# A change to a kernel

A Trainium2 kernel in raw Bass for eight cores. Each change is traced through the code before it is run; then its result is given, and at the end why.

## The inputs

The reference program's inputs, by name, type and shape, before any split over the cores:

~~~text
x: float32 [8, 256, 256]
ctx_1024: float32 [8, 77, 256]
g_xattn: float32 [2]
g_ffn: float32 [2]
L0_xattn_Wq: float32 [256, 256]
L0_xattn_Wk: float32 [256, 256]
L0_xattn_Wv: float32 [256, 256]
L0_xattn_Wo: float32 [256, 256]
L0_ffn_w1: float32 [1024, 256]
L0_ffn_b1: float32 [1024]
L0_ffn_w2: float32 [256, 1024]
L0_ffn_b2: float32 [256]
L1_xattn_W_q: float32 [256, 256]
L1_xattn_W_kv: float32 [256, 512]
L1_xattn_W_proj: float32 [256, 256]
L1_ffn_router_w: float32 [8, 256]
L1_ffn_router_b: float32 [8]
L1_ffn_expert_w: float32 [8, 256, 256]
L1_ffn_expert_b: float32 [8, 256]
~~~

## The kernel

This version passes the check below. Parts that the changes do not touch are left out, as marked.

~~~python
from contextlib import ExitStack
import concourse.bass as bass
from concourse import mybir
import numpy as np
F32 = mybir.dt.float32
F16 = mybir.dt.float16
BF16 = mybir.dt.bfloat16
ALU = mybir.AluOpType
ACT = mybir.ActivationFunctionType
AX = mybir.AxisListType
CORES = 8
P = 128
S, D = 256, 256
T, C = S // P, D // P
KEYS = 77
H, HD = 16, 16
F = 1024
FC = F // P
E = 8
HALF = 512
STRIPES = 4
STRIPE = P // STRIPES
# ... lines 23 to 25 left out
HK = H * KEYS
PC = -(-HK // P)
VH = 3
VW = HD + 1
FIRST_HEAD = [min(P * c // KEYS, H - VH) for c in range(PC)]
# ... lines 31 to 36 stand in the diff
XCLIP = EPS * EPS
HCLIP = EPS * EPS ** 0.5
IDENT, KMASK, VMASK, RANK = 0, P, P + 2 * 8, P + 2 * 8 + PC * VH
CTX = RANK + E
WK0 = CTX + C * KEYS
PACK_A = WK0 + C * D
class Attention:
    def __init__(self, sb, sem, layer, t, banks, x_in, before=None):
        n = f"a{layer}t{t}_"
        self.layer, self.t, self.banks, self.x_in = layer, t, banks, x_in
        self.score_bank = (2, 3, 0, 1) if t == 0 else (0, 1, 2, 3)
# ... lines 48 to 51 left out
        self.centred = sb(n + "centred", [P, D])
        self.xT = sb(n + "xT", [P, C, P])
# ... lines 54 to 60 stand in the diff
        self.x_out = sb(n + "x_out", [P, D])
        n = f"a{t}_"
        self.s_stats = before.s_stats if before else sem(n + "stats_steps")
        self.s_rstd = before.s_rstd if before else sem(n + "rstd_ready")
        self.s_xT_psum = before.s_xT_psum if before else sem(n + "xT_psum")
        self.s_xT = before.s_xT if before else sem(n + "xT_ready")
        self.s_q_psum = before.s_q_psum if before else sem(n + "q_psum")
        self.s_qT = before.s_qT if before else sem(n + "qT_ready")
        self.s_scores = before.s_scores if before else sem(n + "scores_psum")
        self.s_max = before.s_max if before else sem(n + "max_ready")
# ... lines 71 to 78 stand in the diff
        self.s_headsT = before.s_headsT if before else sem(n + "headsT_ready")
        self.s_out_psum = before.s_out_psum if before else sem(n + "out_psum")
        self.s_x_out = before.s_x_out if before else sem(n + "x_out_ready")
    def nth(self, n, steps=1):
        return self.layer * steps + n
    def bank(self, g):
        return self.banks[self.score_bank[g]]
class FeedForward:
    def __init__(self, sb, sem, t, banks):
        n = f"f{t}_"
        self.t, self.banks = t, banks
# ... lines 90 to 94 left out
        self.absmax = sb(n + "absmax", [P, 1])
# ... lines 96 to 101 stand in the diff
        self.sumsq = sb(n + "sumsq", [P, 2])
# ... lines 103 to 115 left out
        self.s_xm = sem(n + "xm_ready")
# ... lines 117 to 123 stand in the diff
        self.s_undo = sem(n + "undo_steps")
# ... lines 125 to 134 left out
        self.t, self.banks, self.spare = t, banks, spare
# ... lines 136 to 140 left out
        self.xT = sb(n + "xT", [P, C, P])
# ... lines 142 to 159 left out
        self.s_router = sem(n + "router_psum")
# ... lines 161 to 170 left out
def flamingo_kernel(nc, x, pack_a, wq0, wv0, wo0, w1, w2, layer1, experts, g_xattn, g_ffn, b1, b2,
                    router_w, router_b, expert_b, out):
    ctx = ExitStack()
    with ctx:
        def sb(n, shape, dt=F32):
            return ctx.enter_context(nc.sbuf_tensor(n, shape, dt))
        def sem(n):
            return ctx.enter_context(nc.semaphore(n))
        psum = [ctx.enter_context(nc.psum_tensor(f"bank{t}", [P, STRIPES, HALF], F32)) for t in range(T)]
        banks = [[psum[t][:, i, :] for i in range(STRIPES)] for t in range(T)]
        x_in = [sb(f"x_in{t}", [P, D]) for t in range(T)]
        first = sb("first", [P, PACK_A])
        ident = first[:, IDENT:IDENT + P]
        key_mask = [first[:, KMASK + 8 * n:KMASK + 8 * (n + 1)] for n in range(2)]
        value_mask = first[:, VMASK:VMASK + PC * VH]
# ... lines 186 to 194 left out
        wo = [wo0_sb, layer1_sb[:, 3, :, :]]
# ... lines 196 to 202 stand in the diff
        eb_sb = sb("eb_sb", [E, D])
        ones = sb("ones", [P, P])
        warm = sb("warm", [P, 64], BF16)
        pick = sb("pick", [KEYS, 3 * KEYS], F16)
        v_parts = sb("v_parts", [KEYS, 2, D], F16)
        minus_half = sb("minus_half", [P, 1])
        minus_magic = sb("minus_magic", [P, 1])
        seen = sb("seen", [P, 1])
# ... lines 211 to 217 stand in the diff
        w12_t = sb("w12_t", [P, 2, FC * D], BF16)
        w1t = w12_t[:, 0, :].rearrange("p (c f) -> p c f", c=C)
        w2t = w12_t[:, 1, :].rearrange("p (f d) -> p f d", f=FC)
        ew_high = sb("ew_high", [P, C, E, D], F16)
        ew_low = sb("ew_low", [P, C, E, D], F16)
        A0 = [Attention(sb, sem, 0, t, banks[t], x_in[t]) for t in range(T)]
        all_scores = [psum[t][:, :, 0:C * SK].rearrange("p g (o n) -> p g o n", o=C) for t in range(T)]
        FF = [FeedForward(sb, sem, t, banks[t]) for t in range(T)]
        A1 = [Attention(sb, sem, 1, t, banks[t], FF[t].x_out, A0[t]) for t in range(T)]
        EX = [Experts(sb, sem, t, banks[t], banks[0][2 + t]) for t in range(T)]
        s_x = [sem(f"x_loaded{t}") for t in range(T)]
        (s_first, s_wq0, s_wv0, s_wo0, s_w1, s_w2, s_layer1, s_ew0, s_ew1, s_gates_in, s_small) = (
# ... lines 230 to 236 stand in the diff
        s_k = [sem(f"k_blocks_ready{n}") for n in range(2)]
        s_v_psum = [sem(f"v_rows_psum{n}") for n in range(2)]
        s_v = [sem(f"v_blocks_ready{n}") for n in range(2)]
        s_v_ones = sem("v_ones_ready")
# ... lines 241 to 243 left out
        s_v_high = [sem(f"v_high{n}") for n in range(2)]
        s_v_low = [sem(f"v_low{n}") for n in range(2)]
        s_abs = [sem(f"abs_summed{n + 1}") for n in range(2)]
        s_abs_psum = [sem(f"abs_psum{n + 1}") for n in range(2)]
        s_mean = [sem(f"weight_mean_steps{n + 1}") for n in range(2)]
# ... lines 249 to 251 left out
        s_v1_copy = sem("values1_copied")
# ... lines 253 to 256 left out
        PIECES = abs_sum.shape[2]
# ... lines 258 to 262 left out
        def _(sp):
            sp.dma_start(x_in[0][:, :], x[0:P, :]).then_inc(s_x[0], 16)
            sp.dma_start(first[:, :], pack_a).then_inc(s_first, 16)
            sp.dma_start(x_in[1][:, :], x[P:S, :]).then_inc(s_x[1], 16)
            sp.dma_start(wq0_sb[:, :, :].rearrange("p c n -> p (c n)"), wq0).then_inc(s_wq0, 16)
            sp.dma_start(wv0_sb[:, :, :].rearrange("p c n -> p (c n)"), wv0).then_inc(s_wv0, 16)
            sp.dma_start(w12[:, 0, :], w1).then_inc(s_w1, 16)
            sp.dma_start(gates[:, 0:2], g_xattn.partition_broadcast(P)).then_inc(s_gates_in, 16)
            sp.dma_start(gates[:, 2:4], g_ffn.partition_broadcast(P)).then_inc(s_gates_in, 16)
# ... lines 272 to 278 stand in the diff
            sp.dma_start(eb_sb[:, :], expert_b).then_inc(s_small, 16)
            for c, done in enumerate((s_ew0, s_ew1)):
                sp.dma_start(ew[:, c, :, :].rearrange("p e n -> p (e n)"), experts[c]).then_inc(done, 16)
            for t in range(T):
                sp.wait_ge(EX[t].s_acc, E + 1)
                sp.dma_start(out[t * P:(t + 1) * P, :], EX[t].acc[0][:, :]).then_inc(EX[t].s_out, 16)
# ... lines 285 to 287 left out
        def _(pe):
            def keys(n, dst):
                pe.wait_ge((s_first, s_layer1)[n], 16)
                for o in range(C):
                    for k in range(C):
                        mm = pe.matmul(dst[o], wk[n][:, k, o * P:(o + 1) * P], ctx1[:, k, :],
                                       start=(k == 0), stop=(k == C - 1))
                    mm.then_inc(s_k_psum[n], 1)
            def values(n, dst):
                pe.wait_ge((s_wv0, s_layer1)[n], 16)
# ... lines 298 to 312 stand in the diff
                    mm = pe.transpose(dst[:, c * P:(c + 1) * P], src[:, c * P:(c + 1) * P], ident)
                mm.then_inc(done, 1)
            def query_turn(a):
                pe.wait_ge(a.s_stats, a.nth(3, 4))
                turn(a.centred, a.banks[0], a.s_xT_psum)
            def query(a):
                pe.wait_ge((s_wq0, s_layer1)[a.layer], 16)
                pe.wait_ge(a.s_xT, a.nth(1))
                for o in range(C):
                    for k in range(C):
                        mm = pe.matmul(a.banks[1][:, o * P:(o + 1) * P], wq[a.layer][:, k, o * P:(o + 1) * P],
                                       a.xT[:, k, :], start=(k == 0), stop=(k == C - 1))
                mm.then_inc(a.s_q_psum, 1)
            def scores(a):
# ... lines 327 to 335 stand in the diff
                        pe.matmul(all_scores[a.t][:, g, o, :], a.qT[rows, o, :],
                                  k_blocks[a.layer][rows, o, :, :].rearrange("p h k -> p (h k)"),
                                  start=True, stop=True, tile_position=(g * STRIPE, 0)).then_inc(a.s_scores, 1)
            def probs_turn(a):
                for b in range(3):
                    chunks = range(4 * b, min(4 * b + 4, PC))
                    last_row = min(P * (chunks[-1] + 1), HK) - 1
                    pe.wait_ge(s_fixed, 6)
                    pe.wait_ge(a.s_shifted, a.nth(C, C))
                    pe.wait_ge(a.s_probs, a.nth(last_row // OK + 1, C))
# ... lines 346 to 367 stand in the diff
            def attn_out(a):
                pe.wait_ge((s_wo0, s_layer1)[a.layer], 16)
                pe.wait_ge(a.s_headsT, a.nth(1))
                for c in range(C):
                    mm = pe.matmul(a.bank(1)[:, 0:D], a.headsT[:, c, :], wo[a.layer][:, c, :],
                                   start=(c == 0), stop=(c == C - 1))
                mm.then_inc(a.s_out_psum, 1)
# ... lines 375 to 392 stand in the diff
                    for n in range(4):
                        at = half * HALF + n * P
                        mm = pe.transpose(f.banks[half][:, n * P:(n + 1) * P], f.hm[:, at:at + P], ident)
                    mm.then_inc(f.s_hmT_psum, 1)
            def ff_out(f):
                pe.wait_ge(s_tern[1], PIECES)
                for c in range(FC):
# ... lines 400 to 403 left out
                    mm = pe.matmul(f.banks[2][:, 0:D], f.hqT[:, c, :], w2t[:, c, :], start=(c == 0), stop=(c == FC - 1))
                mm.then_inc(f.s_y_psum, 1)
            def expert_turn(e):
# ... lines 407 to 417 stand in the diff
            def bias(e):
                pe.wait_ge(e.s_mixT, 1)
                pe.wait_ge(s_small, SMALL)
                pe.matmul(e.banks[1][:, 0:D], e.mixT[:, :], eb_sb[:, :], start=True, stop=True).then_inc(e.s_bias_psum, 1)
            def expert_pair(e, g):
# ... lines 423 to 426 left out
                dst = e.pair_bank(g)
                for n, (xs, ws) in enumerate(((e.xT_high, ew_high), (e.xT_high, ew_low), (e.xT_low, ew_high))):
# ... lines 429 to 435 left out
                    for c in range(C):
                        mm = pe.matmul(dst[:, :], xs[:, c, :], ws[:, c, 2 * g:2 * g + 2, :].rearrange("p e o -> p (e o)"),
                                       start=(n == 0 and c == 0), stop=(n == 2 and c == C - 1))
                mm.then_inc(e.s_pair, 1)
            def keep_warm(n, bank):
                for _ in range(n):
                    pe.matmul(bank[0:64, :], warm[:, :], warm[:, :].unsqueeze(1).to_broadcast([P, HALF // 64, 64]),
                              start=True, stop=True)
            pe.wait_ge(s_fixed, 1)
            keep_warm(13, banks[1][1])
            pe.wait_ge(s_first, 16)
            query_turn(A0[0])
            keys(0, [banks[1][2 + o][:, 0:KEYS] for o in range(C)])
            query(A0[0])
            keep_warm(1, banks[1][1])
            query_turn(A0[1])
            keep_warm(1, banks[1][1])
# ... lines 453 to 470 stand in the diff
            attn_out(A0[1])
# ... lines 472 to 480 stand in the diff
            keep_warm(1, banks[1][3])
# ... lines 482 to 488 stand in the diff
            query_turn(A1[0])
            ff_out(FF[1])
            query(A1[0])
            keep_warm(3, banks[1][3])
            scores(A1[0])
            query_turn(A1[1])
            query(A1[1])
# ... lines 496 to 508 stand in the diff
            heads_turn(A1[1])
            router(EX[0])
            attn_out(A1[1])
            expert_pair(EX[0], 0)
# ... lines 513 to 519 left out
            expert_pair(EX[1], 0)
            expert_pair(EX[1], 1)
            mix_turn(EX[1])
            expert_pair(EX[1], 2)
            keep_warm(1, banks[0][0])
            bias(EX[1])
            expert_pair(EX[1], 3)
        @block.scalar
        def _(act):
            def copy(dst, src, **more):
                return nc.scalar.activation(dst, src, ACT.Copy, **more)
            def turned(a):
                act.wait_ge(a.s_xT_psum, a.nth(1))
                copy(a.xT[:, :, :].rearrange("p c s -> p (c s)"), a.banks[0][:, 0:D]).then_inc(a.s_xT, 1)
# ... lines 534 to 541 left out
            def picks():
                act.wait_ge(s_first, 16)
                for n in range(3):
                    copy(pick[:, n * KEYS:(n + 1) * KEYS], ident[0:KEYS, 0:KEYS]).then_inc(s_pick, 1)
# ... lines 546 to 548 left out
            def soft(a, g):
                if g == 0:
                    act.wait_ge(a.s_rstd, a.nth(1))
# ... lines 552 to 562 stand in the diff
            def value_high(n, src):
                act.wait_ge(s_v_nat[n], 1)
                copy(v_parts[:, 0, :], src[0:KEYS, 0:D]).then_inc(s_v_high[n], 1)
# ... lines 566 to 570 left out
            def ternary(n, i):
                act.wait_ge(s_fixed, 4)
                act.wait_ge(s_round[n], i + 1)
                nc.scalar.activation(piece(w12_t, n, i), piece(w12_r, n, i), ACT.Sign,
                                     bias=minus_magic[:, 0:1]).then_inc(s_tern[n], 1)
# ... lines 576 to 592 stand in the diff
                nc.scalar.activation(w12[:, 0, f.t * F + half * HALF:f.t * F + (half + 1) * HALF], f.hid[:, at], ACT.Square,
                                     accum_out=f.sumsq[:, half:half + 1]).then_inc(f.s_gel, 1)
            def hidden_turned(f):
                act.wait_ge(f.s_hmT_psum, 1)
                copy(f.hqT[:, 0:4, :].rearrange("p c s -> p (c s)"), f.banks[0][:, :], bias=-MAGIC).then_inc(f.s_hqT_act, 1)
# ... lines 598 to 622 left out
            gate_tanh()
# ... lines 624 to 656 stand in the diff
            expert_high(1)
            gelu(FF[1], 0)
# ... lines 659 to 665 stand in the diff
            query(A1[0])
# ... lines 667 to 669 left out
            query(A1[1])
# ... lines 671 to 684 stand in the diff
            router(EX[0])
# ... lines 686 to 692 left out
        def _(dve):
# ... lines 694 to 700 left out
            def key_blocks(src):
                for o in range(C):
# ... lines 703 to 713 stand in the diff
            def norm(a):
                statistics(a.x_in[:, :], a, a.nth(0, 4))
                V.tensor_scalar(a.centred[:, :], a.x_in[:, :], a.mean_var[:, 0:1], None, ALU.subtract).then_inc(a.s_stats, 1)
                V.tensor_scalar(a.var_eps[:, :], a.mean_var[:, 1:2], EPS, None, ALU.add).then_inc(a.s_stats, 1)
# ... lines 718 to 723 left out
            def row_max(a, o):
                dve.wait_ge(a.s_scores, a.nth(C * STRIPES, C * STRIPES))
                V.tensor_reduce(a.row_max[:, 8 * o:8 * (o + 1)].rearrange("p (g h) -> p g h", h=SH), got(a, o),
                                AX.X, ALU.max).then_inc(a.s_max, 1)
            def shift(a, o):
                dve.wait_ge(a.s_max, a.nth(o + 1, C))
# ... lines 730 to 738 stand in the diff
                V.reciprocal(a.den_inv[:, :], got[:, :, HD]).then_inc(a.s_heads, 1)
                dve.wait_ge(a.s_heads, a.nth(1, 2))
                V.tensor_tensor(a.heads[:, :].rearrange("p (h d) -> p h d", h=H), got[:, :, 0:HD],
                                a.den_inv[:, :].unsqueeze(2).to_broadcast([P, H, HD]), ALU.mult).then_inc(a.s_heads, 1)
            def attn_out(a):
                dve.wait_ge(a.s_out_psum, a.nth(1))
# ... lines 745 to 747 left out
            def weight_mean(n, src):
                dve.wait_ge(s_abs_psum[n], 1)
                at = slice(n, n + 1)
                V.tensor_reduce(w_sum[:, at], src, AX.X, ALU.add).then_inc(s_mean[n], 1)
                dve.wait_ge(s_mean[n], 1)
                V.tensor_scalar(w_mean[:, at], w_sum[:, at], 1.0 / (F * D), EPS, ALU.mult, ALU.max).then_inc(s_mean[n], 1)
                dve.wait_ge(s_mean[n], 2)
                V.reciprocal(w_inv[:, at], w_mean[:, at]).then_inc(s_mean[n], 1)
                if n == 0:
                    V.tensor_copy(w_deq[:, at], w_mean[:, at]).then_inc(s_mean[n], 1)
                else:
                    dve.wait_ge(s_gate, 1)
                    V.tensor_scalar(w_deq[:, at], w_mean[:, at], gates[:, 2:3], None, ALU.mult).then_inc(s_mean[n], 1)
# ... lines 761 to 765 left out
            def ff_step(f):
# ... lines 767 to 771 left out
                V.reciprocal(f.step_inv[:, :], f.step[:, :]).then_inc(f.s_scale, 1)
            def ff_round(f):
                dve.wait_ge(f.s_scale, 3)
                V.tensor_scalar(f.xm[:, :], f.centred[:, :], f.step_inv[:, 0:1], MAGIC, ALU.mult, ALU.add).then_inc(f.s_xm, 1)
            def ff_undo(f):
                dve.wait_ge(s_mean[0], 4)
# ... lines 778 to 791 stand in the diff
                                apply_absolute_value=True).then_inc(f.s_hscale, 1)
            def hidden_step(f, half):
                dve.wait_ge(f.s_hscale, half * 2 + 1)
                if half == 0:
                    V.tensor_scalar(f.hstep[:, 0:1], f.hmax[:, 0:1], HCLIP, 1.0 / LEVELS, ALU.max, ALU.mult).then_inc(f.s_hscale, 1)
# ... lines 797 to 801 left out
            def hidden_round(f):
                dve.wait_ge(f.s_hscale, 5)
                for half in range(2):
                    at = slice(half * HALF, (half + 1) * HALF)
                    V.tensor_scalar(f.hm[:, at], f.hid[:, at], f.hstep_inv[:, 0:1], MAGIC, ALU.mult, ALU.add).then_inc(f.s_hm, 1)
            def hidden_norm(f):
                dve.wait_ge(f.s_gel, 4)
                V.tensor_scalar(f.hsum[:, :], f.sumsq[:, 0:1], f.sumsq[:, 1:2], F * EPS, ALU.add, ALU.add).then_inc(f.s_hsum, 1)
            def hidden_undo(f):
# ... lines 811 to 817 stand in the diff
                dve.wait_ge(f.s_hmT_psum, 2)
                V.tensor_scalar(f.hqT[:, 4:8, :].rearrange("p c s -> p (c s)"), f.banks[1][:, :], -MAGIC, None,
# ... lines 820 to 826 stand in the diff
            def expert_stats(e):
                dve.wait_ge(A1[e.t].s_x_out, A1[e.t].nth(1))
                statistics(A1[e.t].x_out[:, :], e)
                V.tensor_scalar(e.var_eps[:, :], e.mean_var[:, 1:2], EPS, None, ALU.add).then_inc(e.s_stats, 1)
# ... lines 831 to 858 left out
            def add_expert(e, n):
# ... lines 860 to 865 left out
                before = e.acc[(step - 1) % 2] if step else A1[e.t].x_out
# ... lines 867 to 879 left out
            dve.wait_ge(s_first, 16)
# ... lines 881 to 884 left out
            row_max(A0[0], 0)
# ... lines 886 to 907 stand in the diff
            ff_step(FF[0])
            attn_out(A0[1])
            ff_round(FF[0])
# ... lines 911 to 918 stand in the diff
            hidden_step(FF[0], 0)
# ... lines 920 to 929 stand in the diff
            hidden_max(FF[1], 1)
# ... lines 931 to 944 left out
            shift(A1[0], 0)
# ... lines 946 to 956 stand in the diff
            heads(A1[1])
# ... lines 958 to 985 left out
        def _(pool):
# ... lines 987 to 1010 left out
            def weight_round(n, i):
                pool.wait_ge(s_mean[n], 3)
                G.tensor_scalar(piece(w12_r, n, i), piece(w12, n, i), w_inv[:, n:n + 1], MAGIC, ALU.mult,
                                ALU.add).then_inc(s_round[n], 1)
            def key_blocks():
                pool.wait_ge(s_pair_mask, 2)
                pool.wait_ge(s_k1_copy, 1)
# ... lines 1018 to 1026 stand in the diff
                root(a.rstd, a.var_eps, a.s_stats, a.nth(4, 4), a.s_rstd)
            gate_b2()
# ... lines 1029 to 1042 left out
            root(FF[0].hnorm, FF[0].hsum, FF[0].s_hsum, 1, FF[0].s_norm)
            key_blocks()
# ... lines 1045 to 1051 stand in the diff
            expert_low(2)
            expert_scale(3)
# ... lines 1054 to 1071 left out
        for row in range(P):
            cst[row, KMASK + 8 * n + row // HD] = SCALES[n]
    for c in range(PC):
        for row in range(P):
# ... lines 1076 to 1097 left out
    for core in range(CORES):
# ... lines 1099 to 1108 left out
~~~

## The check

Each version is built for the chip and then run in the instruction-level simulator with its race detector on. The run must end, and the outputs must be finite and agree with the reference within bounds. A version can fail by a data race, a semaphore race, a deadlock, NaN or inf, wrong values, a read of memory that it has not written, or a refusal by the build. The simulator fills memory that was never written with NaN and refuses most reads of bytes that still belong to an earlier tile. The race detector takes semaphore waits and drains, with what follows from them, as order. Queue order serves between TensorE's matmuls and transposes, except in the row-tile case below; on another engine it does not order a compute instruction's write after an earlier compute instruction's read, whatever the distance. It also counts as data races, when nothing orders them, two engines on one PSUM bank and 32-partition quadrant, reads included; two matmuls from different row tiles of one tiling mode into one bank and quadrant; and two Pool instructions in which different Q7 cores both read or both write the same 16 partitions, the cores being counted from each operand's start partition. A wait on an engine's compute instruction covers its earlier compute instructions. Most reads of SBUF or PSUM bytes last written under another tensor's name are refused, padding included.

## Change 1, to the kernel above

~~~diff
--- before.py
+++ after.py
@@ -31,6 +31,7 @@
 EPS = 1e-5
 MAGIC = 12582912.0
 WSCALE = 1024.0
+PSCALE = 16384.0
 WARM_UP = 8
 SCALES = (HD ** -0.5, 1.0 / HD ** -0.5)
 LEVELS = 127.0
@@ -54,7 +55,7 @@
         self.qT = sb(n + "qT", [P, C, P])
         self.row_max = sb(n + "row_max", [P, H])
         self.probs = before.probs if before else sb(n + "probs", [P, PC * P])
-        self.probsT = before.probsT if before else sb(n + "probsT", [P, PC, P])
+        self.probsT = before.probsT if before else sb(n + "probsT", [P, 2, PC, P], F16)
         self.den_inv = sb(n + "den_inv", [P, H])
         self.heads = sb(n + "heads", [P, D])
         self.headsT = sb(n + "headsT", [P, C, P])
@@ -71,8 +72,8 @@
         self.s_shifted = before.s_shifted if before else sem(n + "shifted_ready")
         self.s_probs = before.s_probs if before else sem(n + "probs_ready")
         self.s_probsT_psum = before.s_probsT_psum if before else sem(n + "probsT_psum")
-        self.s_probsT_act = before.s_probsT_act if before else sem(n + "probsT_by_act")
-        self.s_probsT_dve = before.s_probsT_dve if before else sem(n + "probsT_by_dve")
+        self.s_probsT_high = before.s_probsT_high if before else sem(n + "probsT_high_ready")
+        self.s_probsT_low = before.s_probsT_low if before else sem(n + "probsT_low_ready")
         self.s_heads_psum = before.s_heads_psum if before else sem(n + "heads_psum")
         self.s_heads = before.s_heads if before else sem(n + "heads_steps")
         self.s_headsT_psum = before.s_headsT_psum if before else sem(n + "headsT_psum")
@@ -96,6 +97,7 @@
         self.step = sb(n + "step", [P, 1])
         self.step_inv = sb(n + "step_inv", [P, 1])
         self.undo = sb(n + "undo", [P, 2])
+        self.undo_invT = sb(n + "undo_invT", [STRIPE + 1, P])
         self.xm = sb(n + "xm", [P, D])
         self.xqT = sb(n + "xqT", [P, C, P], BF16)
         self.hid = sb(n + "hid", [P, F])
@@ -117,7 +119,6 @@
         self.s_xmT_psum = sem(n + "xmT_psum")
         self.s_xqT = sem(n + "xqT_ready")
         self.s_h_psum = sem(n + "h_psum")
-        self.s_hid = sem(n + "hid_ready")
         self.s_gel = sem(n + "gelus_and_squares")
         self.s_hsum = sem(n + "hsum_ready")
         self.s_hscale = sem(n + "hscale_steps")
@@ -196,7 +197,7 @@
         w12 = sb("w12", [P, 2, FC * D])
         ew = sb("ew", [P, C, E, D])
         gates = sb("gates", [P, 4])
-        b1_sb = sb("b1_sb", [P, F])
+        b1_rows = sb("b1_rows", [STRIPE + 1, HALF])
         b2_sb = sb("b2_sb", [P, D])
         rw_sb = sb("rw_sb", [P, C, E])
         rb_sb = sb("rb_sb", [1, E])
@@ -211,7 +212,7 @@
         table = sb("table", [P, 3])
         pair_mask = sb("pair_mask", [P, 2, SH])
         k_blocks = [sb(f"k_blocks{n}", [P, C, SH, KEYS]) for n in range(2)]
-        v_blocks = [sb(f"v_blocks{n}", [P, PC, VH, VW]) for n in range(2)]
+        v_blocks = [sb(f"v_blocks{n}", [P, 2, PC, VH, VW], F16) for n in range(2)]
         abs_sum = sb("abs_sum", [P, 2, 4])
         w_sum, w_mean, w_inv, w_deq = (sb(n, [P, 2]) for n in ("w_sum", "w_mean", "w_inv", "w_deq"))
         w12_r = sb("w12_r", [P, 2, FC * D])
@@ -230,7 +231,7 @@
             sem(n) for n in ("first_loaded", "wq0_loaded", "wv0_loaded", "wo0_loaded", "w1_loaded", "w2_loaded",
                              "layer1_loaded", "experts_loaded0", "experts_loaded1", "gates_loaded",
                              "small_loaded"))
-        SMALL = 5 * 16
+        SMALL = 6 * 16
         s_fixed = sem("fixed_ready")
         s_gate = sem("gates_ready")
         s_k_psum = [sem(f"k_psum{n}") for n in range(2)]
@@ -272,7 +273,9 @@
             sp.dma_start(wo0_sb[:, :, :].rearrange("p c n -> p (c n)"), wo0).then_inc(s_wo0, 16)
             sp.dma_start(w12[:, 1, :], w2).then_inc(s_w2, 16)
             sp.dma_start(layer1_sb[:, :, :, :].rearrange("p w c n -> p (w c n)"), layer1).then_inc(s_layer1, 16)
-            sp.dma_start(b1_sb[:, :], b1.partition_broadcast(P)).then_inc(s_small, 16)
+            for half in range(2):
+                sp.dma_start(b1_rows[half * STRIPE:half * STRIPE + 1, :],
+                             b1[half * HALF:(half + 1) * HALF].rearrange("(a f) -> a f", a=1)).then_inc(s_small, 16)
             sp.dma_start(b2_sb[:, :], b2.partition_broadcast(P)).then_inc(s_small, 16)
             sp.dma_start(rw_sb[:, :, :].rearrange("p c e -> p (c e)"), router_w).then_inc(s_small, 16)
             sp.dma_start(rb_sb[:, :], router_b.rearrange("(a e) -> a e", a=1)).then_inc(s_small, 16)
@@ -298,15 +301,14 @@
                 for k in range(C):
                     mm = pe.matmul(dst[0:KEYS, 0:D], ctx1[:, k, :], wv[n][:, k, :], start=(k == 0), stop=(k == C - 1))
                 mm.then_inc(s_v_nat[n], 1)
-            def value_rows(n, dst):
+            def value_rows(n, half, dst):
                 pe.wait_ge(s_pick, 3)
-                pe.wait_ge(s_v_low[n], 1)
+                pe.wait_ge((s_v_high, s_v_low)[half][n], 1)
                 for c in range(PC):
                     at = P * c % KEYS
                     h = FIRST_HEAD[c]
-                    for half in range(2):
-                        mm = pe.matmul(dst[:, c * VH * HD:(c + 1) * VH * HD], pick[:, at:at + P],
-                                       v_parts[:, half, h * HD:(h + VH) * HD], start=(half == 0), stop=(half == 1))
+                    mm = pe.matmul(dst[:, c * VH * HD:(c + 1) * VH * HD], pick[:, at:at + P],
+                                   v_parts[:, half, h * HD:(h + VH) * HD], start=True, stop=True)
                 mm.then_inc(s_v_psum[n], 1)
             def turn(src, dst, done):
                 for c in range(C):
@@ -327,9 +329,9 @@
                 pe.wait_ge(a.s_qT, a.nth(1))
                 pe.wait_ge(s_k[a.layer], C)
                 if a.layer == 0 and a.t == 1:
-                    pe.wait_ge(s_v[0], 1)
-                if a.layer == 1 and a.t == 0:
-                    pe.wait_ge(s_v1_copy, 1)
+                    pe.wait_ge(s_v[0], 2)
+                if a.layer == 1:
+                    pe.wait_ge(s_v1_copy, 2)
                 for o in range(C):
                     for g in range(STRIPES):
                         rows = slice(g * STRIPE, (g + 1) * STRIPE)
@@ -346,22 +348,22 @@
                     for n, c in enumerate(chunks):
                         mm = pe.transpose(a.bank(b)[:, n * P:(n + 1) * P], a.probs[:, c * P:(c + 1) * P], ident)
                     mm.then_inc(a.s_probsT_psum, 1)
-            def weigh(a, chunks=range(PC)):
-                pe.wait_ge(s_v[a.layer], 1)
-                pe.wait_ge(s_v_ones, 2)
-                for c in chunks:
-                    if c == 0:
-                        pe.wait_ge(a.s_probsT_act, a.nth(1, 2))
-                    if c == 4:
-                        pe.wait_ge(a.s_probsT_dve, a.nth(1))
-                    if c == 8:
-                        pe.wait_ge(a.s_probsT_act, a.nth(2, 2))
-                    h = FIRST_HEAD[c]
-                    mm = pe.matmul(a.bank(3)[:, h * VW:(h + VH) * VW], a.probsT[:, c, :],
-                                   v_blocks[a.layer][:, c, :, :].rearrange("p h w -> p (h w)"),
-                                   start=(c == 0), stop=(c == PC - 1), skip_group_check=True)
-                    if c == PC - 1:
-                        mm.then_inc(a.s_heads_psum, 1)
+            def weigh(a, b):
+                if b == 0:
+                    pe.wait_ge(s_v[a.layer], 2)
+                    pe.wait_ge(s_v_ones, 4)
+                chunks = range(4 * b, min(4 * b + 4, PC))
+                for part, parts_of_v in ((0, (0, 1)), (1, (0,))):
+                    pe.wait_ge((a.s_probsT_high, a.s_probsT_low)[part], a.nth(b + 1, 3))
+                    for c in chunks:
+                        h = FIRST_HEAD[c]
+                        for v in parts_of_v:
+                            mm = pe.matmul(a.bank(3)[:, h * VW:(h + VH) * VW], a.probsT[:, part, c, :],
+                                           v_blocks[a.layer][:, v, c, :, :].rearrange("p h w -> p (h w)"),
+                                           start=(c == 0 and part == 0 and v == 0), stop=(c == PC - 1 and part == 1),
+                                           skip_group_check=True)
+                if b == 2:
+                    mm.then_inc(a.s_heads_psum, 1)
             def heads_turn(a):
                 pe.wait_ge(a.s_heads, a.nth(2, 2))
                 turn(a.heads, a.bank(0), a.s_headsT_psum)
@@ -375,18 +377,32 @@
             def weight_sum(n, dst):
                 pe.wait_ge(s_fixed, 3)
                 pe.wait_ge(s_abs[n], PIECES)
+                if n == 0:
+                    pe.wait_ge(A0[0].s_probsT_low, 3)
+                else:
+                    pe.wait_ge(s_mean[0], 1)
                 pe.matmul(dst, ones[:, :], abs_sum[:, n, :], start=True, stop=True).then_inc(s_abs_psum[n], 1)
             def ff_turn(f):
                 pe.wait_ge(f.s_xm, 1)
+                if f.t == 0:
+                    pe.wait_ge(s_mean[1], 1)
                 turn(f.xm, f.banks[0], f.s_xmT_psum)
+            def undo_turn(f):
+                pe.wait_ge(f.s_undo, 2)
+                pe.transpose(f.banks[2][0:STRIPE + 1, 0:P], f.undo[:, 1:2].to_broadcast([P, STRIPE + 1]),
+                             ident).then_inc(f.s_xmT_psum, 1)
             def hidden(f):
-                pe.wait_ge(f.s_xqT, 1)
+                pe.wait_ge(f.s_xqT, 2)
                 pe.wait_ge(s_tern[0], PIECES)
                 for half in range(2):
                     for k in range(C):
-                        mm = pe.matmul(f.banks[1 + half][:, :], f.xqT[:, k, :], w1t[:, k, half * HALF:(half + 1) * HALF],
-                                       start=(k == 0), stop=(k == C - 1))
-                    mm.then_inc(f.s_h_psum, 1)
+                        pe.matmul(f.banks[1 + half][:, :], f.xqT[:, k, :], w1t[:, k, half * HALF:(half + 1) * HALF],
+                                  start=(k == 0), stop=False)
+                pe.wait_ge(s_small, SMALL)
+                for half in range(2):
+                    row = slice(half * STRIPE, half * STRIPE + 1)
+                    pe.matmul(f.banks[1 + half][:, :], f.undo_invT[row, :], b1_rows[row, :], start=False, stop=True,
+                              tile_position=(half * STRIPE, 0)).then_inc(f.s_h_psum, 1)
             def hidden_turn(f):
                 for half in range(2):
                     pe.wait_ge(f.s_hm, half + 1)
@@ -407,11 +423,12 @@
                 pe.wait_ge(e.s_stats, 4)
                 turn(e.xn, e.banks[0], e.s_xT_psum)
             def router(e):
+                pe.wait_ge(s_small, SMALL)
+                pe.matmul(e.banks[1][:, 0:E], ones[0:1, :], rb_sb[:, :], start=True, stop=False)
                 pe.wait_ge(e.s_xT, 1)
-                pe.wait_ge(s_small, SMALL)
                 for c in range(C):
-                    pe.matmul(e.banks[1][:, 0:E], e.xT[:, c, :], rw_sb[:, c, :], start=(c == 0), stop=False)
-                pe.matmul(e.banks[1][:, 0:E], ones[0:1, :], rb_sb[:, :], start=False, stop=True).then_inc(e.s_router, 1)
+                    mm = pe.matmul(e.banks[1][:, 0:E], e.xT[:, c, :], rw_sb[:, c, :], start=False, stop=(c == C - 1))
+                mm.then_inc(e.s_router, 1)
             def mix_turn(e):
                 pe.wait_ge(e.s_route, 8)
                 pe.transpose(e.banks[1][0:E, 0:P], e.mix[:, :], ident).then_inc(e.s_mixT_psum, 1)
@@ -453,18 +470,21 @@
             scores(A0[0])
             values(0, banks[1][3])
             query(A0[1])
-            value_rows(0, banks[1][2])
+            value_rows(0, 0, banks[1][2])
+            value_rows(0, 1, banks[1][3])
             scores(A0[1])
             probs_turn(A0[0])
             keep_warm(1, banks[0][1])
-            weight_sum(0, A0[0].bank(3)[:, H * VW:H * VW + PIECES])
-            pe.wait_ge(s_mean[0], 1)
-            weigh(A0[0])
+            weigh(A0[0], 0)
+            weigh(A0[0], 1)
+            weigh(A0[0], 2)
             probs_turn(A0[1])
-            weight_sum(1, banks[0][A0[0].score_bank[2]][:, D:D + PIECES])
             heads_turn(A0[0])
-            weigh(A0[1])
-            pe.wait_ge(s_mean[1], 1)
+            weigh(A0[1], 0)
+            weigh(A0[1], 1)
+            weigh(A0[1], 2)
+            weight_sum(0, banks[0][0][:, D:D + PIECES])
+            weight_sum(1, banks[0][0][:, D:D + PIECES])
             attn_out(A0[0])
             heads_turn(A0[1])
             keep_warm(1, banks[0][1])
@@ -472,9 +492,11 @@
             pe.wait_ge(A0[0].s_x_out, 1)
             keys(1, [banks[0][3][:, o * KEYS:(o + 1) * KEYS] for o in range(C)])
             ff_turn(FF[0])
+            undo_turn(FF[0])
             hidden(FF[0])
             values(1, banks[1][3][:, 0:D])
             ff_turn(FF[1])
+            undo_turn(FF[1])
             hidden(FF[1])
             keep_warm(3, banks[0][1])
             hidden_turn(FF[0])
@@ -482,7 +504,8 @@
             ff_out(FF[0])
             keep_warm(3, banks[1][3])
             pe.wait_ge(s_k1_copy, 1)
-            value_rows(1, banks[0][3])
+            value_rows(1, 0, banks[0][3])
+            value_rows(1, 1, banks[1][3])
             keep_warm(1, banks[1][3])
             hidden_turn(FF[1])
             keep_warm(1, banks[1][3])
@@ -496,13 +519,16 @@
             keep_warm(3, banks[1][3])
             scores(A1[1])
             probs_turn(A1[0])
-            weigh(A1[0], range(4))
-            weigh(A1[0], range(4, PC))
+            weigh(A1[0], 0)
+            weigh(A1[0], 1)
+            weigh(A1[0], 2)
             keep_warm(1, banks[0][0])
             probs_turn(A1[1])
             heads_turn(A1[0])
             attn_out(A1[0])
-            weigh(A1[1])
+            weigh(A1[1], 0)
+            weigh(A1[1], 1)
+            weigh(A1[1], 2)
             keep_warm(2, banks[0][0])
             expert_turn(EX[0])
             keep_warm(1, banks[1][2])
@@ -552,11 +578,11 @@
                 act.wait_ge(a.s_shifted, a.nth(g + 1, C))
                 nc.scalar.activation(a.probs[:, g * OK:(g + 1) * OK], a.probs[:, g * OK:(g + 1) * OK], ACT.Exp,
                                      scale=a.rstd[:, 0:1]).then_inc(a.s_probs, 1)
-            def probs_turned(a, b):
+            def probs_high(a, b):
                 act.wait_ge(a.s_probsT_psum, a.nth(b + 1, 3))
                 n = min(4, PC - 4 * b)
-                copy(a.probsT[:, 4 * b:4 * b + n, :].rearrange("p c s -> p (c s)"),
-                     a.bank(b)[:, 0:n * P]).then_inc(a.s_probsT_act, 1)
+                copy(a.probsT[:, 0, 4 * b:4 * b + n, :].rearrange("p c s -> p (c s)"),
+                     a.bank(b)[:, 0:n * P], scale=PSCALE).then_inc(a.s_probsT_high, 1)
             def heads_turned(a):
                 act.wait_ge(a.s_headsT_psum, a.nth(1))
                 copy(a.headsT[:, :, :].rearrange("p c s -> p (c s)"), a.bank(0)[:, 0:D]).then_inc(a.s_headsT, 1)
@@ -576,17 +602,22 @@
             def key_copy():
                 act.wait_ge(s_k_psum[1], C)
                 copy(keys1, banks[0][3][:, 0:C * KEYS]).then_inc(s_k1_copy, 1)
-            def value_copy():
-                act.wait_ge(s_v_psum[1], 1)
-                copy(v_blocks[1][:, :, :, 0:HD].rearrange("p c h d -> p (c h) d"),
-                     banks[0][3][:, 0:PC * VH * HD].rearrange("p (c d) -> p c d", d=HD)).then_inc(s_v1_copy, 1)
+            def value_copy(half):
+                act.wait_ge(s_v_psum[1], half + 1)
+                copy(v_blocks[1][:, half, :, :, 0:HD].rearrange("p c h d -> p (c h) d"),
+                     banks[half][3][:, 0:PC * VH * HD].rearrange("p (c d) -> p c d", d=HD)).then_inc(s_v1_copy, 1)
             def ff_turned(f):
                 act.wait_ge(f.s_xmT_psum, 1)
                 copy(f.xqT[:, :, :].rearrange("p c s -> p (c s)"), f.banks[0][:, 0:D], bias=-MAGIC).then_inc(f.s_xqT, 1)
+            def undo_turned(f):
+                act.wait_ge(f.s_xmT_psum, 2)
+                copy(f.undo_invT[:, :], f.banks[2][0:STRIPE + 1, 0:P]).then_inc(f.s_xqT, 1)
             def gelu(f, half):
-                act.wait_ge(f.s_hid, half + 1)
+                act.wait_ge(f.s_h_psum, half + 1)
+                act.wait_ge(f.s_undo, 1)
                 at = slice(half * HALF, (half + 1) * HALF)
-                nc.scalar.activation(f.hid[:, at], f.hid[:, at], ACT.Gelu).then_inc(f.s_gel, 1)
+                nc.scalar.activation(f.hid[:, at], f.banks[1 + half][:, :], ACT.Gelu,
+                                     scale=f.undo[:, 0:1]).then_inc(f.s_gel, 1)
             def square(f, half):
                 act.wait_ge(f.s_gel, half + 1)
                 at = slice(half * HALF, (half + 1) * HALF)
@@ -624,33 +655,37 @@
             soft(A0[0], 1)
             weight_abs(0, 2)
             weight_abs(0, 3)
-            probs_turned(A0[0], 0)
-            probs_turned(A0[0], 2)
+            probs_high(A0[0], 0)
+            probs_high(A0[0], 1)
+            probs_high(A0[0], 2)
             soft(A0[1], 0)
             weight_abs(1, 0)
             weight_abs(1, 1)
             soft(A0[1], 1)
             weight_abs(1, 2)
             weight_abs(1, 3)
-            probs_turned(A0[1], 0)
+            probs_high(A0[1], 0)
+            probs_high(A0[1], 1)
+            probs_high(A0[1], 2)
+            heads_turned(A0[0])
+            heads_turned(A0[1])
             ternary(0, 0)
-            probs_turned(A0[1], 2)
-            heads_turned(A0[0])
+            ternary(0, 1)
+            ternary(0, 2)
+            ternary(0, 3)
             ternary(1, 0)
             ternary(1, 1)
             ternary(1, 2)
-            ternary(0, 1)
-            heads_turned(A0[1])
-            ternary(0, 2)
             ternary(1, 3)
             expert_high(0)
-            ternary(0, 3)
             ff_turned(FF[0])
+            undo_turned(FF[0])
             gelu_table()
             gelu(FF[0], 0)
             value_high(1, banks[1][3][:, 0:D])
             gelu(FF[0], 1)
             ff_turned(FF[1])
+            undo_turned(FF[1])
             square(FF[0], 0)
             key_copy()
             square(FF[0], 1)
@@ -659,7 +694,8 @@
             gelu(FF[1], 1)
             hidden_turned(FF[0])
             square(FF[1], 0)
-            value_copy()
+            value_copy(0)
+            value_copy(1)
             hidden_turned(FF[1])
             square(FF[1], 1)
             turned(A1[0])
@@ -671,14 +707,16 @@
             exp_table()
             soft(A1[0], 0)
             soft(A1[0], 1)
-            probs_turned(A1[0], 0)
-            probs_turned(A1[0], 2)
+            probs_high(A1[0], 0)
+            probs_high(A1[0], 1)
+            probs_high(A1[0], 2)
             soft(A1[1], 0)
             soft(A1[1], 1)
             heads_turned(A1[0])
-            probs_turned(A1[1], 0)
+            probs_high(A1[1], 0)
+            probs_high(A1[1], 1)
             expert_high(4)
-            probs_turned(A1[1], 2)
+            probs_high(A1[1], 2)
             expert_high(5)
             expert_turned(EX[0])
             heads_turned(A1[1])
@@ -703,11 +741,16 @@
                     dve.wait_ge(s_k_psum[0], o + 1)
                     V.tensor_tensor(k_blocks[0][:, o, :, :], src[o].unsqueeze(1).to_broadcast([P, SH, KEYS]),
                                     pair_mask[:, 0, :].unsqueeze(2).to_broadcast([P, SH, KEYS]), ALU.mult).then_inc(s_k[0], 1)
-            def value_blocks(src):
-                dve.wait_ge(s_v_psum[0], 1)
-                V.tensor_tensor(v_blocks[0][:, :, :, 0:HD].rearrange("p c h d -> p (c h) d"),
+            def value_blocks(half, src):
+                dve.wait_ge(s_v_psum[0], half + 1)
+                V.tensor_tensor(v_blocks[0][:, half, :, :, 0:HD].rearrange("p c h d -> p (c h) d"),
                                 src[:, 0:PC * VH * HD].rearrange("p (c d) -> p c d", d=HD),
                                 value_mask.unsqueeze(2).to_broadcast([P, PC * VH, HD]), ALU.mult).then_inc(s_v[0], 1)
+            def value_ones():
+                dve.wait_ge(s_first, 16)
+                for n in range(2):
+                    V.memset(v_blocks[n][:, 1, :, :, HD].rearrange("p c h -> p (c h)"), 0.0).then_inc(s_v_ones, 1)
+                    V.tensor_copy(v_blocks[n][:, 0, :, :, HD].rearrange("p c h -> p (c h)"), value_mask).then_inc(s_v_ones, 1)
             def value_low(n, src):
                 dve.wait_ge(s_v_high[n], 1)
                 V.tensor_tensor(v_parts[:, 1, :], src[0:KEYS, 0:D], v_parts[:, 0, :], ALU.subtract).then_inc(s_v_low[n], 1)
@@ -730,9 +773,13 @@
                 V.tensor_tensor(a.probs[:, o * OK:(o + 1) * OK].rearrange("p (g h k) -> p g h k", g=STRIPES, h=SH), got(a, o),
                                 a.row_max[:, 8 * o:8 * (o + 1)].rearrange("p (g h) -> p g h", h=SH).unsqueeze(3)
                                 .to_broadcast([P, STRIPES, SH, KEYS]), ALU.subtract).then_inc(a.s_shifted, 1)
-            def probs_turned(a):
-                dve.wait_ge(a.s_probsT_psum, a.nth(2, 3))
-                V.tensor_copy(a.probsT[:, 4:8, :].rearrange("p c s -> p (c s)"), a.bank(1)[:, :]).then_inc(a.s_probsT_dve, 1)
+            def probs_low(a, b):
+                dve.wait_ge(a.s_probsT_high, a.nth(b + 1, 3))
+                n = min(4, PC - 4 * b)
+                V.scalar_tensor_tensor(a.probsT[:, 1, 4 * b:4 * b + n, :].rearrange("p c s -> p (c s)"),
+                                       a.bank(b)[:, 0:n * P], PSCALE,
+                                       a.probsT[:, 0, 4 * b:4 * b + n, :].rearrange("p c s -> p (c s)"),
+                                       ALU.mult, ALU.subtract).then_inc(a.s_probsT_low, 1)
             def heads(a):
                 dve.wait_ge(a.s_heads_psum, a.nth(1))
                 got = a.bank(3)[:, 0:H * VW].rearrange("p (h w) -> p h w", h=H)
@@ -778,14 +825,8 @@
                 dve.wait_ge(f.s_norm, 1)
                 dve.wait_ge(f.s_scale, 2)
                 V.tensor_scalar(f.undo[:, 0:1], f.step[:, :], f.norm[:, 0:1], w_deq[:, 0:1], ALU.mult, ALU.mult).then_inc(f.s_undo, 1)
-            def hidden(f, half):
-                dve.wait_ge(f.s_h_psum, half + 1)
-                if half == 0:
-                    dve.wait_ge(f.s_undo, 1)
-                    dve.wait_ge(s_small, SMALL)
-                at = slice(half * HALF, (half + 1) * HALF)
-                V.scalar_tensor_tensor(f.hid[:, at], f.banks[1 + half][:, :], f.undo[:, 0:1], b1_sb[:, at],
-                                       ALU.mult, ALU.add).then_inc(f.s_hid, 1)
+                dve.wait_ge(f.s_undo, 1)
+                V.reciprocal(f.undo[:, 1:2], f.undo[:, 0:1]).then_inc(f.s_undo, 1)
             def hidden_max(f, half):
                 dve.wait_ge(f.s_gel, half + 1)
                 V.tensor_reduce(f.hmax[:, half:half + 1], f.hid[:, half * HALF:(half + 1) * HALF], AX.X, ALU.max,
@@ -811,7 +852,7 @@
                 dve.wait_ge(s_mean[1], 4)
                 dve.wait_ge(f.s_hscale, 4)
                 V.tensor_scalar(f.hundo[:, 0:1], f.hstep[:, 1:2], w_deq[:, 1:2], F ** 0.5, ALU.mult, ALU.mult).then_inc(f.s_undo, 1)
-                dve.wait_ge(f.s_undo, 2)
+                dve.wait_ge(f.s_undo, 3)
                 dve.wait_ge(f.s_norm, 2)
                 V.tensor_scalar(f.hundo[:, 1:2], f.hundo[:, 0:1], f.hnorm[:, 0:1], None, ALU.mult).then_inc(f.s_undo, 1)
             def hidden_turned(f):
@@ -820,7 +861,7 @@
                                 ALU.add).then_inc(f.s_hqT_dve, 1)
             def ff_out(f):
                 dve.wait_ge(f.s_y_psum, 1)
-                dve.wait_ge(f.s_undo, 3)
+                dve.wait_ge(f.s_undo, 4)
                 dve.wait_ge(f.s_x_bias, 1)
                 V.scalar_tensor_tensor(f.x_out[:, :], f.banks[2][:, 0:D], f.hundo[:, 1:2], f.x_bias[:, :],
                                        ALU.mult, ALU.add).then_inc(f.s_x_out, 1)
@@ -886,22 +927,25 @@
             shift(A0[0], 0)
             value_low(0, banks[1][3])
             row_max(A0[0], 1)
-            dve.wait_ge(s_first, 16)
-            for n in range(2):
-                V.tensor_copy(v_blocks[n][:, :, :, HD].rearrange("p c h -> p (c h)"), value_mask).then_inc(s_v_ones, 1)
-            value_blocks(banks[1][2])
+            value_ones()
+            value_blocks(0, banks[1][2])
+            value_blocks(1, banks[1][3])
             shift(A0[0], 1)
             for a in A0:
                 V.memset(a.probs[:, HK:], 0.0).then_inc(s_fixed, 1)
             row_max(A0[1], 0)
             row_max(A0[1], 1)
             shift(A0[1], 0)
-            weight_mean(0, A0[0].bank(3)[:, H * VW:H * VW + PIECES])
-            probs_turned(A0[0])
+            probs_low(A0[0], 0)
+            probs_low(A0[0], 1)
+            probs_low(A0[0], 2)
             shift(A0[1], 1)
             heads(A0[0])
-            probs_turned(A0[1])
-            weight_mean(1, banks[0][A0[0].score_bank[2]][:, D:D + PIECES])
+            probs_low(A0[1], 0)
+            probs_low(A0[1], 1)
+            probs_low(A0[1], 2)
+            weight_mean(0, banks[0][0][:, D:D + PIECES])
+            weight_mean(1, banks[0][0][:, D:D + PIECES])
             heads(A0[1])
             attn_out(A0[0])
             ff_norm(FF[0], A0[0].x_out)
@@ -911,8 +955,6 @@
             ff_norm(FF[1], A0[1].x_out)
             ff_undo(FF[0])
             ff_step(FF[1])
-            hidden(FF[0], 0)
-            hidden(FF[0], 1)
             ff_round(FF[1])
             hidden_max(FF[0], 0)
             ff_undo(FF[1])
@@ -920,10 +962,8 @@
             hidden_max(FF[0], 1)
             value_low(1, banks[1][3][:, 0:D])
             hidden_step(FF[0], 1)
-            hidden(FF[1], 0)
             hidden_norm(FF[0])
             hidden_round(FF[0])
-            hidden(FF[1], 1)
             hidden_max(FF[1], 0)
             hidden_turned(FF[0])
             hidden_step(FF[1], 0)
@@ -946,11 +986,15 @@
             shift(A1[0], 1)
             row_max(A1[1], 0)
             row_max(A1[1], 1)
-            probs_turned(A1[0])
+            probs_low(A1[0], 0)
+            probs_low(A1[0], 1)
+            probs_low(A1[0], 2)
             shift(A1[1], 0)
             shift(A1[1], 1)
             heads(A1[0])
-            probs_turned(A1[1])
+            probs_low(A1[1], 0)
+            probs_low(A1[1], 1)
+            probs_low(A1[1], 2)
             attn_out(A1[0])
             expert_stats(EX[0])
             expert_norm(EX[0])
@@ -1018,9 +1062,9 @@
                 for o in range(C):
                     G.tensor_tensor(k_blocks[1][:, o, :, :], keys1[:, o * KEYS:(o + 1) * KEYS].unsqueeze(1).to_broadcast([P, SH, KEYS]),
                                     pair_mask[:, 1, :].unsqueeze(2).to_broadcast([P, SH, KEYS]), ALU.mult).then_inc(s_k[1], 1)
-            def value_blocks():
-                pool.wait_ge(s_v1_copy, 1)
-                own = v_blocks[1][:, :, :, 0:HD].rearrange("p c h d -> p (c h) d")
+            def value_blocks(half):
+                pool.wait_ge(s_v1_copy, half + 1)
+                own = v_blocks[1][:, half, :, :, 0:HD].rearrange("p c h d -> p (c h) d")
                 G.tensor_tensor(own, own, value_mask.unsqueeze(2).to_broadcast([P, PC * VH, HD]), ALU.mult).then_inc(s_v[1], 1)
             pool.wait_ge(s_fixed, 2)
             for a in A0:
@@ -1045,7 +1089,8 @@
             root(FF[1].hnorm, FF[1].hsum, FF[1].s_hsum, 1, FF[1].s_norm)
             root(A1[0].rstd, A1[0].var_eps, A1[0].s_stats, A1[0].nth(4, 4), A1[0].s_rstd)
             root(A1[1].rstd, A1[1].var_eps, A1[1].s_stats, A1[1].nth(4, 4), A1[1].s_rstd)
-            value_blocks()
+            value_blocks(0)
+            value_blocks(1)
             expert_scale(1)
             expert_low(1)
             expert_scale(2)
~~~

### Trace

1. Hunks in order.
 - `PSCALE = 16384.0` is added.
 - `probsT` becomes F16 `[P, 2, PC, P]`; its semaphores become `s_probsT_high` and `s_probsT_low`.
 - `undo_invT [33, P]` is added and `s_hid` removed. `b1_sb [P, F]` becomes `b1_rows [33, 512]`. `v_blocks` becomes F16 with a high/low axis. `SMALL` is 6*16.
 - SP loads b1 as two rows, at partitions 0 and 32.
 - PE: `value_rows` takes one half per call; `scores` waits on `s_v` 2 and `s_v1_copy` 2; `weigh` goes by block b; `weight_sum` gains waits; `undo_turn` is new; `hidden` adds the bias by row tiles; the router bias comes first. In the PE program, `weight_sum` moves to `banks[0][0]`, and layer 1's second half of value rows goes to `banks[1][3]`.
 - ACT: `probs_high`, `value_copy(half)`, `undo_turned`, Gelu straight from PSUM, and a new order.
 - DVE: `value_blocks(half)`, `value_ones`, `probs_low`, a reciprocal in `ff_undo`, shifted `s_undo` counts, and a new order.
 - Pool: `value_blocks(half)`.

2. Space and shapes. HK = 16*77 = 1232 and PC = 10. `probsT` was 10*128*4 = 5120 bytes per partition and is now 2*10*128*2 = 5120. `v_blocks` is also unchanged, at 10*51*4 = 2*10*51*2. `b1` falls from 4096 to 2048 bytes, and two `undo_invT` add 1024. There is no growth.

3. Small loads. The increments on `s_small` are two b1 rows, b2, rw, rb and eb, which makes six DMAs, or 96. `SMALL` matches, and waiting for the total avoids the partial-count hazard.

4. Layer 0 values. `values(0, banks[1][3])` is read by `value_high` and `value_low`. `value_rows(0, 0, banks[1][2])` waits on `s_v_high`; the key block in that bank was consumed, since `scores(A0[0])` waited `s_k` at C. Could half 1 overwrite `banks[1][3]` too early? It waits `s_v_low`, whose DVE instruction itself waited `s_v_high`, so both readers have finished. `scores(A0[1])` waits `s_v[0]` at 2, which covers both `value_blocks` reads.

5. `weigh`. For b = 0 the chunks are 0 to 3, for b = 1 they are 4 to 7, for b = 2 they are 8 and 9. Each takes high times both v parts, then low times v high. The only `start` is at c = 0, part 0, v = 0, which clears the whole bank's written-bits; later columns overwrite once and then add, as the Trainium skill's PSUM page says. Probabilities up to 1 scale to 16384, within F16, and the ones column carries the same scale, which the division cancels. The low ones are memset to 0.0 and the high ones copied; `s_v_ones` reaches 4. All these bytes are written before `weigh` reads them.

6. `probs_low` reads `bank(b)` on DVE while ACT reads PSUM as well. Do they collide? `probs_low` waits `s_probsT_high` at b+1 for its own bank, so ACT is already past it. Its operands are one PSUM and one SBUF tensor, which is legal for VectorE.

7. `weight_sum` in `banks[0][0][:, 256:256+PIECES]`. For t = 0 `bank(2)` is `banks[0][0]`. Call 0 waits `A0[0].s_probsT_low` at 3, so the block there has been read. Call 1 waits `s_mean[0]` at 1, after the reduce of call 0. `ff_turn(FF[0])` waits `s_mean[1]` at 1. The bank is clean throughout. DVE has `probs_low(A0[1], 2)` ahead of `weight_mean(0)`, and its inputs come from ACT work ahead of the ternaries, so no cycle shows among the printed lines.

8. Feed-forward. `undo_turn` writes `banks[2][0:33, 0:128]` from a `[128, 33]` broadcast, and `undo_turned` copies it out; `hidden` waits `s_xqT` at 2 before rewriting bank 2. The bias matmuls use rows 0 and 32 with tile positions (0,0) and (32,0), into banks 1 and 2 respectively. Two row tiles of one mode therefore do not share a bank. The sum is (acc + b1/undo), and Gelu's `scale=f.undo[:, 0:1]` restores acc*undo + b1. `s_undo` counts 1, 2, 3, 4, matching the waits at 1, 2, 3 and 4.

9. Router bias first. It no longer waits for `s_xT` before writing `banks[0][1]`. Is `A1[0].bank(3)`, the same bank, still being read? `heads_turn(A1[0])` earlier on PE waited `s_heads` for the second step, which ends that read.

10. Layer 1 values. The new PE order is `value_rows(1, 0, banks[0][3])`, `value_rows(1, 1, banks[1][3])`, then the unchanged `keep_warm(1, banks[1][3])`. The first target is free, because `pe.wait_ge(s_k1_copy, 1)` precedes it. The second waits `s_v_low[1]`, so the natural values in `banks[1][3]` have been read.

11. What separates half 1's result from that `keep_warm`? `value_rows(1, 1, ...)` writes `dst[:, 0:480]` on all 128 partitions, and its last matmul raises `s_v_psum[1]` to 2. ACT's `value_copy(1)` waits `s_v_psum[1]` at 2 and reads `banks[1][3][:, 0:480]`. The next PE instruction is the `keep_warm` matmul, which writes `bank[0:64, :]`, all 512 columns of that same bank. Its body contains no `wait_ge`, and nothing stands between the two calls.

12. Could a later wait rescue it? The first candidate is in `hidden_turn(FF[1])` (`f.s_hm`), which is after the overwrite; `scores` waits `s_v1_copy` at 2 later still. On ACT, `value_copy(1)` has `hidden_turned(FF[0])`, `square(FF[1], 0)` and `value_copy(0)` in front of it, so it normally runs after the PE has moved on. Before the change the rows went to `banks[0][3]`, apart from this warm-up bank. A PE write and an ACT read of the same bytes in quadrants 0 and 1 are therefore unordered.

13. There is a second conflict behind it: after `hidden_turn(FF[1])`, another `keep_warm(1, banks[1][3])` repeats the write. Its wait is `f.s_hm`, from DVE, and the printed lines show no chain from ACT's `value_copy(1)` to it. The values copied would also be warm-up products on partitions 0 to 63, a wrong-values effect downstream.

14. Weighing. Steps 2 to 9 close. Steps 11 and 12 give an unordered PE write against an ACT read on every schedule, since no semaphore relates them. The race detector should name it before the output comparison is reached. The forecast is a data race on PSUM bank `banks[1][3]` between the warm-up matmul and `value_copy(1)`.

Verdict before the run: it fails with a data race (chance of passing: 4 in 100).

### Result

The version failed with a data race.

~~~text
PsumBankConflict: PSUM bank conflict (core 0): Activation READ(bank1) and the earlier PE WRITE(bank1) both use PSUM bank 7, partitions 0-31, and nothing orders them: the earlier instruction is PE instruction #229 and engine Activation is only synchronized with PE instructions through #228.
Prior Instruction I-396 :  PE Matmult out=[dt.float32@bank1_set+1536:[[2048, 64], [1, 512]]] in=[dt.bfloat16@warm_set:[[64, 128], [0, 8], [1, 64]], dt.bfloat16@warm_set:[[64, 128], [1, 64]]] start_tensor_calc=True stop_tensor_calc=True tile_size=(128, 64) tile_position=(0, 0) 
Current Instruction I-828 : ACT Activation wait:S[v_rows_psum1]>=2 out=[dt.float16@v_blocks1_set+510:[[1020, 128], [17, 30], [1, 16]]] in=[dt.float32@bank1_set+1536:[[2048, 128], [1, 480]], 0, 1, 0] func=ActivationFunctionType.Copy  update:S[values1_copied]++1
~~~

## Trying a fix

Step 11 found it: PE #229 is the `keep_warm` matmul after `value_rows(1, 1, banks[1][3])`, #228 raises `s_v_psum[1]` to 2, and I-828 is `value_copy(1)` reading bank 7, which is `banks[1][3]`. Step 13's second `keep_warm` needs the same cure: drained `banks[0][0]`.

~~~diff
--- before.py
+++ after.py
@@ -507,7 +507,7 @@
             value_rows(1, 0, banks[0][3])
             value_rows(1, 1, banks[1][3])
-            keep_warm(1, banks[1][3])
+            keep_warm(1, banks[0][0])
             hidden_turn(FF[1])
-            keep_warm(1, banks[1][3])
+            keep_warm(1, banks[0][0])
             query_turn(A1[0])
             ff_out(FF[1])
~~~

Both warm-ups leave the bank that `value_copy(1)` reads. The next `keep_warm(3, banks[1][3])` follows `query(A1[0])`, whose `s_xT` wait covers that copy. `banks[0][0]` should be free: `ff_out(FF[0])` likely waits, in left-out lines, for ACT's copy out of it, and `query_turn(A1[0])` rewrites it later in queue order. No count or size changes. The main risk is a later fault in layer 1 or the experts that this stop hid. Chance of passing: 77 in 100.

The patched version passed the check.

The run, in the simulator and not on a chip, confirms that moving both warm-ups to `banks[0][0]` cures the fault. It adds no wait and gives up no part of the change. The two moves were not run apart, so the need for the second rests on the code. That ACT has drained `banks[0][0]` by then leans on left-out lines of `ff_out`, as the forecast admitted. The printed lines show no other warm-up that writes `banks[1][3]` between `value_rows(1, 1, ...)` and a wait that covers the copy.

## Why change 1 failed

The rule comes from the check: two engines on one PSUM bank and 32-partition quadrant need order, reads included. Before the change the value rows went to `banks[0][3]`, apart from the warm-ups. A chip would be harmed too if the accesses meet: the Trainium skill's PSUM page says such a pair raises `PSUM_COLLISION` and the colliding read returns wrong data. A warm-up that lands first replaces values even without an overlap.

The trace in hindsight. The trace's forecast was right. Step 11 decided it, with step 12 showing that no later wait helps; the message confirms the pair.

Step 13's second conflict is real in the code, though no message names it. ACT's `hidden_turned(FF[1])`, queued after `value_copy(1)`, needs the first half's transposes of `hidden_turn(FF[1])`, and DVE's `hidden_round` issues both halves after one wait, so neither `s_hm` wait there can stand behind an ACT instruction queued after the copy. The copy's own `s_v1_copy` is waited for, in the printed lines, only by `scores` and Pool's `value_blocks`, and both come later. The patched version moves that warm-up as well.

Step 12's "normally runs after" is a timing guess that the finding does not need. The patched version keeps the row-tiled bias, the `weight_sum` moves and the router order, so steps 7 to 9 stand in the simulator.

To carry over. When a change gives a PSUM bank a new result for another engine to read, check that every later matmul that touches the same 32-partition quadrants of that bank, warm-up matmuls with no wait included, is ordered after that reader, by a wait on it or by waits that cover it.
